# A change to a kernel

A Trainium2 kernel in raw Bass. Each change is traced through the code before it is run; then its result is given, and at the end why.

## The inputs

The reference program's inputs, by name, type and shape:

~~~text
x: float32 [4, 512, 256]
ctx_1024: float32 [4, 512, 256]
g_xattn: float32 [1]
g_ffn: float32 [1]
L0_xattn_Wq: float32 [256, 256]
L0_xattn_bq: float32 [256]
L0_xattn_Wk: float32 [256, 256]
L0_xattn_bk: float32 [256]
L0_xattn_Wv: float32 [256, 256]
L0_xattn_bv: float32 [256]
L0_xattn_Wf: float32 [16, 64]
L0_xattn_bf: float32 [64]
L0_xattn_Wo: float32 [256, 256]
L0_xattn_bo: float32 [256]
L0_ffn_index_b: int32 [512]
L0_ffn_index_t: int32 [512]
L0_ffn_sw1: float32 [128, 256]
L0_ffn_sb1: float32 [128]
L0_ffn_sw2: float32 [128, 256]
L0_ffn_sb2: float32 [128]
L0_ffn_sw3: float32 [256, 128]
L0_ffn_sb3: float32 [256]
L0_ffn_s_ln_g: float32 [128]
L0_ffn_s_ln_b: float32 [128]
L0_ffn_sg_w: float32 [1, 256]
L0_ffn_sg_b: float32 [1]
L0_ffn_eg_w: float32 [8, 256]
L0_ffn_eg_b: float32 [8]
L0_ffn_exp_bias: float32 [8]
L0_ffn_ew1: float32 [8, 128, 256]
L0_ffn_eb1: float32 [8, 128]
L0_ffn_ew2: float32 [8, 128, 256]
L0_ffn_eb2: float32 [8, 128]
L0_ffn_ew3: float32 [8, 256, 128]
L0_ffn_eb3: float32 [8, 256]
L0_ffn_sel_ln_g: float32 [128]
L0_ffn_sel_ln_b: float32 [128]
~~~

## The kernel

This version passes the check below. Parts that the changes do not touch are left out, as marked.

~~~python
from contextlib import ExitStack
import concourse.bass as bass
from concourse import mybir
P = 128
F32 = mybir.dt.float32
F32R = mybir.dt.float32r
BF16 = mybir.dt.bfloat16
I32 = mybir.dt.int32
U32 = mybir.dt.uint32
ALU = mybir.AluOpType
ACT = mybir.ActivationFunctionType
AX_X = mybir.AxisListType.X
LN_EPS = 1e-5
ATT_EPS = 1e-8
def flamingo_block(nc, x, ctx_t, w_q, w_k, w_v, w_o, w_f_diag, rows_a, rows_b, cols, sw12, sw3, w_gate, ew, eb, index,
                   ident, part_mask, out):
    NB, S, D = 4, 512, x.shape[1]
    N = NB * S
    T = S // P
    KD = D // P
    HD, FD = 16, w_f_diag.shape[1] // 8
    PAIRS = D // (2 * HD)
    PG = PAIRS // KD
    H = sw3.shape[0]
    E = w_gate.shape[1] - 1
    EP = E // 2
    MT = index.shape[2]
    M = MT * P
    EC = ew.shape[1]
    ECB = EC // NB
    assert 2 * FD == P and H == P and PG == 4 and T == 4 and MT == 4 and KD == 2 and ECB * NB == EC
    R_BV, R_BF, R_BO, R_GX = 0, D, D + FD, 2 * D + FD
    R_SB, R_GB, R_XB = 0, 2 * H + D, 2 * H + D + E + 1
    C_BQ, C_BK, C_BF, C_SG, C_SB, C_EG, C_EB = 0, 2, 4, 5, 6, 7, 8
    scratch_x1 = nc.dram_tensor("scratch_x1", (N, D), F32).ap()
    scratch_sh = nc.dram_tensor("scratch_sh", (N, D), F32).ap()
    def by_tile(a):
        return a.rearrange("(g p) d -> p g d", p=P)
    def by_k(a):
        return a.rearrange("(k p) n -> p k n", p=P)
    with ExitStack() as ctx:
        def sb(name, shape, dt=F32):
            return ctx.enter_context(nc.sbuf_tensor(name, shape, dt))
        def sb_split(name, shape):
            return sb(name + "_hi", shape, F32R), sb(name + "_lo", shape, F32R)
        def sem(name):
            return ctx.enter_context(nc.semaphore(name))
# ... lines 48 to 80 left out
        qT2 = sb_split("qT", [P, KD, S])
        full = sb("full", [P, KD, S])
        kf = sb("kf", [P, T, PAIRS * P])
        kf_sum = sb("kf_sum", [P, PAIRS * P])
# ... lines 85 to 121 left out
        gidx = sb("gidx", [P, MT], U32)
        sidx = sb("sidx", [P, MT], U32)
        stg = sb("stg", [P, MT, 6])
        mvg = sb("mvg", [P, MT, 2])
        veg = sb("veg", [P, MT])
        nmg = sb("nmg", [P, MT])
        rsg = sb("rsg", [P, MT])
        lg = sb("lg", [P, MT, E + 1])
        sc = sb("sc", [P, MT, E + 1])
        sx = sb("sx", [P, MT, E])
        rank_w = sb("rank_w", [P, MT, E])
        eq = sb("eq", [P, MT, E])
        mx = sb("mx", [P, MT])
        m2 = sb("m2", [P, MT])
        oh = sb("oh", [P, MT, E])
        oh3 = sb("oh3", [P, MT, 3, E], BF16)
        top = sb("top", [P, MT])
        dif = sb("dif", [P, MT])
        swt = sb("swt", [P, 2, MT])
        cw = sb("cw", [P, 2, MT])
        ohT = sb("ohT", [3 * E, MT, P], BF16)
        stm = sb("stm", [P, MT, 6])
        mvm = sb("mvm", [P, MT, 2])
        vem = sb("vem", [P, MT])
        nmm = sb("nmm", [P, MT])
        rsm = sb("rsm", [P, MT])
        bank = [ctx.enter_context(nc.psum_tensor(f"bank{i}", [P, 512], F32)) for i in range(8)]
        down_bank = [bank[n] for n in (5, 6, 7, 5, 6, 7, 5, 6, 0, 1, 2, 3, 5, 6, 7, 0)]
        down_before = [max((v for v in range(u) if down_bank[v] is down_bank[u]), default=None) for u in range(16)]
        def halves(b):
            return b[:].rearrange("p (t d) -> p t d", t=2)
        def quarters(b):
            return b[:].rearrange("p (t d) -> p t d", t=4)
        in_wk, in_ctx_a, in_ctx_b, in_ctx, in_pm, in_wv, in_x0, in_x, in_cols, in_rows, in_id, in_wq, in_wf, in_wo, in_ffn, in_moe, in_wg, in_idx, in_ew = (
            sem(n) for n in ("in_wk", "in_ctx_a", "in_ctx_b", "in_ctx", "in_pm", "in_wv", "in_x0", "in_x", "in_cols", "in_rows", "in_id", "in_wq",
                             "in_wf", "in_wo", "in_ffn", "in_moe", "in_wg", "in_idx", "in_ew"))
        x1_stored, sh_stored, out_stored, xg_in, shg_in, scattered = (
            sem(n) for n in ("x1_stored", "sh_stored", "out_stored", "xg_in", "shg_in", "scattered"))
        consts_ready, tanh_ready, tbo_ready, bf_consts, parts = (
            sem(n) for n in ("consts_ready", "tanh_ready", "tbo_ready", "bf_consts", "parts"))
        st1_ready, mv1_ready, ve_ready = (sem(n) for n in ("st1_ready", "mv1_ready", "ve_ready"))
        x_cur_in, cur_ready, held, pool_held, act_held = (
            sem(n) for n in ("x_cur_in", "cur_ready", "held", "pool_held", "act_held"))
        (w_hi, w_lo, ctx0_hi, ctx_hi, ctx_ready, ew_hi, ew_lo, kT_hi, kT_ready, xnT_hi, xnT_ready, qT_hi, qT_ready,
         aT_hi, aT_ready) = (
            sem(n) for n in ("w_hi", "w_lo", "ctx0_hi", "ctx_hi", "ctx_ready", "ew_hi", "ew_lo", "kT_hi", "kT_ready",
                             "xnT_hi", "xnT_ready", "qT_hi", "qT_ready", "aT_hi", "aT_ready"))
        pe_k, pe_v, pe_xt, pe_q, pe_kf, pe_qf, pe_kv, pe_kvt, pe_den, pe_num, pe_wo = (
            sem(n) for n in ("pe_k", "pe_v", "pe_xt", "pe_q", "pe_kf", "pe_qf", "pe_kv", "pe_kvt", "pe_den", "pe_num", "pe_wo"))
        (xn_ready, xb_ready, v_ready, kf_added, kf_ready, kfs_part, kfs_ready, qf_ready, kvs_ready, kvd_zero, kvd_ready,
         den_ready, rden_ready, at_ready, x1_ready) = (
            sem(n) for n in ("xn_ready", "xb_ready", "v_ready", "kf_added", "kf_ready", "kfs_part", "kfs_ready",
                             "qf_ready", "kvs_ready", "kvd_zero", "kvd_ready", "den_ready", "rden_ready", "at_ready",
                             "x1_ready"))
        st2_ready, mv2_ready = (sem(n) for n in ("st2_ready", "mv2_ready"))
        pe_h, pe_zt, pe_y, rows_lo_ready = (sem(n) for n in ("pe_h", "pe_zt", "pe_y", "rows_lo_ready"))
        last_xn_ready = sem("last_xn_ready")
        (sg_ready, hu_ready, hz_ready, st3_ready, mv3_ready, ve3_ready, rs3_ready,
         zn_ready, z_hi, zT_ready, sh_ready, yo_ready) = (
            sem(n) for n in ("sg_ready", "hu_ready", "hz_ready", "st3_ready",
                             "mv3_ready", "ve3_ready", "rs3_ready", "zn_ready", "z_hi", "zT_ready", "sh_ready",
                             "yo_ready"))
        idx_step, idx_ready, dve_g, rsg_ready, xgn_ready, pe_xgt, xgT_hi, xgT_ready, pe_gate, gate_added, sc_ready = (
            sem(n) for n in ("idx_step", "idx_ready", "dve_g", "rsg_ready", "xgn_ready", "pe_xgt", "xgT_hi", "xgT_ready",
                             "pe_gate", "gate_added", "sc_ready"))
        rank_ready, route_step, dif_ready, swt_ready, oh_ready, oh3_ready, pe_oht, ohT_ready, pe_eb, ebs_ready = (
            sem(n) for n in ("rank_ready", "route_step", "dif_ready", "swt_ready", "oh_ready", "oh3_ready", "pe_oht",
                             "ohT_ready", "pe_eb", "ebs_ready"))
        cw_ready, base_step = sem("cw_ready"), sem("base_step")
        (h_pick, h_two, h_half, y_pick, y_two, y_half, f_step) = (
            sem(n) for n in ("h_pick", "h_two", "h_half", "y_pick", "y_two", "y_half", "f_step"))
        h_sum, y_sum = sem("h_sum"), sem("y_sum")
        (pe_hm, h_part, hs_ready, sgm_ready, dve_m, ve_m_ready, rsm_ready, znm_ready, pe_ztm, zm_hi, zTm_ready,
         pe_ym, y_part, base_ready, fin_ready) = (
            sem(n) for n in ("pe_hm", "h_part", "hs_ready", "sgm_ready", "dve_m", "ve_m_ready", "rsm_ready", "znm_ready",
                             "pe_ztm", "zm_hi", "zTm_ready", "pe_ym", "y_part", "base_ready", "fin_ready"))
        block = ctx.enter_context(nc.Block())
        def row(a, n):
            return rows_sb[:, a:a + n]
        def row2(a, n):
            return rows2_sb[:, a:a + n]
        def col(a):
            return cols_sb[:, a:a + 1]
        def bc(a, n):
            return a.unsqueeze(1).to_broadcast([P, n, a.shape[1]])
        def bcl(a, n):
            return a.unsqueeze(2).to_broadcast([P, a.shape[1], n])
        def staged(n, like):
            a = stage[:, n, :]
            return a.rearrange("p (k n) -> p k n", k=like.shape[1]) if len(like.shape) == 3 else a[:, 0:like.shape[1]]
        SPLITS = [(staged(n, w[0]), w, s_, v) for n, (w, s_, v) in enumerate(
            ((wk2, in_wk, 16), (wv2, in_wv, 16), (wq2, in_wq, 16), (wf2, in_wf, 16), (wo2, in_wo, 16),
             (sw12_2, in_ffn, 32), (sw3_2, in_ffn, 32)))]
        W_K, W_V, W_Q, W_F, W_O, W_SW12, W_SW3 = (n + 1 for n in range(7))
        @block.sync
        def _(sp):
            ctx_v = by_k(ctx_t)
            xv = by_tile(x)
            sp.dma_start(SPLITS[0][0], by_k(w_k)).then_inc(in_wk, 16)
            for k in range(KD):
                sp.dma_start(ctx_sb[:, k, :], ctx_v[:, k, 0:S]).then_inc((in_ctx_a, in_ctx_b)[k], 16)
            sp.dma_start(xs[:, 0:T, :], xv[:, 0:T, :]).then_inc(in_x0, 16)
            for n in range(1, 4):
                src = (w_v, w_q, w_f_diag)[n - 1]
                sp.dma_start(SPLITS[n][0], src if n == 3 else by_k(src)).then_inc(SPLITS[n][2], 16)
            sp.dma_start(rows_sb[:], rows_a.partition_broadcast(P)).then_inc(in_rows, 16)
            sp.dma_start(rows2_sb[:], rows_b.partition_broadcast(P)).then_inc(in_moe, 16)
            sp.dma_start(SPLITS[4][0], by_k(w_o)).then_inc(in_wo, 16)
            sp.dma_start(SPLITS[5][0], by_k(sw12)).then_inc(in_ffn, 16)
            sp.dma_start(SPLITS[6][0], sw3).then_inc(in_ffn, 16)
            for n in range(3):
                sp.dma_start(eb_st[n * E:n * E + E, :], eb).then_inc(in_moe, 16)
            sp.dma_start(xs[:, T:NB * T, :], xv[:, T:NB * T, :]).then_inc(in_x, 16)
            sp.dma_start(ew_st[:], ew[:, 0:ECB, :]).then_inc(in_ew, 16)
            sp.dma_start(wg_sb[:], by_k(w_gate)).then_inc(in_wg, 16)
            s1, s2, o = by_tile(scratch_x1), by_tile(scratch_sh), by_tile(out)
            def load_cur(b):
                sp.dma_start(x_cur[:], xs[:, bass.ds(b * T, T), :]).then_inc(x_cur_in, 16)
            def load_batch(b):
                sp.wait_ge(ctx_ready, b + 1)
                sp.dma_start(ctx_sb[:], ctx_v[:, :, bass.ds(b * S, S)]).then_inc(in_ctx, 16)
                sp.wait_ge(ew_lo, ECB * b)
                sp.dma_start(ew_st[:], ew[:, bass.ds(b * ECB, ECB), :]).then_inc(in_ew, 16)
            def store_x1(b):
                sp.wait_ge(x1_ready, 2 * b + 2)
                sp.dma_start(s1[:, bass.ds(b * T, T), :], x1[:, bass.ds(b * T, T), :]).then_inc(x1_stored, 16)
            sp.wait_ge(in_x, 16)
            load_cur(1)
            with sp.Fori(1, NB - 1) as b:
                load_batch(b)
                sp.wait_ge(xn_ready, 4 * b + 4)
                load_cur(b + 1)
            load_batch(NB - 1)
            store_x1(0)
            sp.wait_ge(xn_ready, 4 * NB)
            load_cur(0)
            with sp.Fori(1, NB) as b:
                store_x1(b)
            with sp.Fori(0, NB) as b:
                sp.wait_ge(sh_ready, 2 * b + 4)
                sp.dma_start(s2[:, bass.ds(b * T, T), :], sh).then_inc(sh_stored, 16)
                sp.wait_ge(yo_ready, 2 * b + 4)
                sp.dma_start(o[:, bass.ds(b * T, T), :], yo).then_inc(out_stored, 16)
            sp.wait_ge(scattered, 16 * MT)
        @block.tensor
        def _(pe):
            def mm3(dst, lhs, rhs, start, stop):
                pe.matmul(dst, lhs[0], rhs[0], start=start, stop=False)
                pe.matmul(dst, lhs[1], rhs[0], start=False, stop=False)
                return pe.matmul(dst, lhs[0], rhs[1], start=False, stop=stop)
            def cut(pair, *at):
                return tuple(a[at] for a in pair)
            ALL = slice(None)
            def tok(t):
                return slice(t * P, (t + 1) * P)
            def transposes(src, dst, k, done):
                for t in range(T):
                    last = pe.transpose(dst[:, t * P:(t + 1) * P], src[:, t, k * P:(k + 1) * P], ident_sb[:])
                last.then_inc(done, 1)
            def rows_t(n, waits, into=(bank[0], bank[1]), last_batch=False):
                if last_batch:
                    pe.wait_ge(last_xn_ready, T)
                else:
                    pe.wait_ge(xn_ready, 4 * n + 4)
                for k in range(KD):
                    if waits:
                        pe.wait_ge(xnT_hi, 2 * n - 1 + k)
                    transposes(xn, into[k], k, pe_xt)
            def out_proj(b, dsts):
                pe.wait_ge(aT_ready, 2 * b + 2)
                for n, dst in enumerate(dsts):
                    for t in (2 * n, 2 * n + 1):
                        for k in range(KD):
                            last = mm3(halves(dst)[:, t % 2, :], cut(aT2, ALL, k, tok(t)), cut(wo2, ALL, k),
                                       k == 0, k == KD - 1)
                    last.then_inc(pe_wo, 1)
            def key_features(b, j):
                t, c = j // 2, j % 2
                mm3(bank[2 + j % 4][:], cut(kT2, ALL, c, tok(t)), cut(wf2, ALL), True, True).then_inc(pe_kf, 1)
            def query_features(b, p):
                if p < 4:
                    pe.wait_ge(kf_added, 8 * b + p + 5)
                else:
                    pe.wait_ge(qf_ready, 8 * b + p - 3)
                mm3(bank[2 + p % 4][:], cut(wf2, ALL, slice((p % PG) * P, (p % PG + 1) * P)), cut(qT2, ALL, p // PG),
                    True, True).then_inc(pe_qf, 1)
# ... lines 308 to 387 left out
                pe.wait_ge(kvd_ready, 2 * b + 2)
                for n in (1, 0):
                    for c in range(KD):
                        if n:
                            pe.wait_ge(qf_ready, 8 * b + 6 + 2 * c)
                        for g in range(PG):
                            last = pe.matmul(bank[2 + 2 * c + n][32 * g:32 * g + 32, :], kvd[:, KD * n + c, g, :],
                                             qf[:, PG * c + g, :], start=True, stop=True)
                        last.then_inc(pe_den if n else pe_num, 1)
            attention(0, True)
            pe.wait_ge(w_lo, W_O)
            with pe.Fori(1, NB) as b:
                attention(b, False)
            def bias(dst, at_):
                pe.matmul(dst, ones3[:], bias3[:, at_:at_ + 256], start=True, stop=False)
            def ffn_up(b, n):
                for t in (2 * n, 2 * n + 1):
                    dst = halves(bank[6 + n])[:, t % 2, :]
                    bias(dst, R_SB)
                    for k in range(KD):
                        last = mm3(dst, cut(ffn_rows2[b], ALL, k, tok(t)), cut(sw12_2, ALL, k), False, k == KD - 1)
                last.then_inc(pe_h, 1)
            def up_again(b):
                if b < NB - 1:
                    pe.wait_ge(xnT_ready, 2 * NB + 2 * b + 2)
                else:
                    pe.wait_ge(rows_lo_ready, KD)
                for n in range(2):
                    pe.wait_ge(hz_ready, 2 * b - 1 + n)
                    ffn_up(b, n)
            def z_t(b):
                if b:
                    pe.wait_ge(z_hi, b)
                pe.wait_ge(zn_ready, 4 * b + 4)
                for t in range(T):
                    last = pe.transpose(bank[4][:, t * P:(t + 1) * P], zn[:, t, :], ident_sb[:])
                last.then_inc(pe_zt, 1)
            def ffn_down(b, halves_=(0, 1)):
                pe.wait_ge(zT_ready, b + 1)
                pe.wait_ge(x1_ready, 2 * NB)
                for n in halves_:
                    pe.wait_ge(sh_ready, 2 * b + 1 + n)
                    pe.wait_ge(yo_ready, 2 * b + 1 + n)
                    for t in (2 * n, 2 * n + 1):
                        dst = halves(bank[2 + n])[:, t % 2, :]
                        bias(dst, R_SB + 2 * H)
                        last = mm3(dst, cut(zT2[b % 2], ALL, tok(t)), cut(sw3_2, ALL), False, True)
                    last.then_inc(pe_y, 1)
            pe.wait_ge(w_lo, W_SW3)
            pe.wait_ge(bf_consts, 3)
            pe.wait_ge(parts, 5)
            pe.wait_ge(xnT_ready, 2 * NB + 2)
            ffn_up(0, 0)
            ffn_up(0, 1)
            rows_t(NB + 1, True)
            rows_t(NB + 2, True)
            out_proj(NB - 1, (bank[2], bank[3]))
            up_again(1)
            z_t(0)
            up_again(2)
            ffn_down(0)
            rows_t(NB + 3, True, last_batch=True)
            z_t(1)
            up_again(3)
            ffn_down(1, (0,))
            z_t(2)
            ffn_down(1, (1,))
            ffn_down(2)
            pe.wait_ge(xgn_ready, 1)
            for k in range(KD):
                transposes(xgn, bank[k], k, pe_xgt)
            z_t(NB - 1)
            pe.wait_ge(xgT_hi, KD)
            pe.wait_ge(in_wg, 16)
            pe.wait_ge(hz_ready, 2 * NB)
            for t in range(MT):
                for k in range(KD):
                    last = pe.matmul(bank[7][:, t * (E + 1):(t + 1) * (E + 1)], full[:, k, t * P:(t + 1) * P],
                                     wg_sb[:, k, :], start=(k == 0), stop=(k == KD - 1))
            last.then_inc(pe_gate, 1)
            def expert_up(t, j):
                if t and j < 2:
                    pe.wait_ge(h_pick, 4 * (t - 1) + 2 * j + 2)
                elif t:
                    pe.wait_ge(h_part, 4 * (t - 1) + 2 * j - 2)
                for k in range(KD):
                    last = mm3(bank[j][:], cut(xgT2, ALL, k, tok(t)), cut(ew2, ALL, k * EP + j), k == 0, k == KD - 1)
                last.then_inc(pe_hm, 1)
            def expert_bias(t):
                if t:
                    pe.wait_ge(ebs_ready, t)
                pe.matmul(bank[7][:], ohT[:, t, :], eb3p[:], start=True, stop=True).then_inc(pe_eb, 1)
            def z_expert_t(t):
                pe.wait_ge(znm_ready, t + 1)
                if t:
                    pe.wait_ge(zm_hi, t)
                else:
                    pe.wait_ge(z_hi, NB)
                pe.transpose(bank[4][:, 0:P], znm[:, t % 2, :], ident_sb[:]).then_inc(pe_ztm, 1)
            def expert_down(t):
                pe.wait_ge(zTm_ready, t + 1)
                for j in range(EP):
                    u = EP * t + j
                    if down_before[u] is not None:
                        before, jb = down_before[u] // EP, down_before[u] % EP
                        if jb < 2:
                            pe.wait_ge(y_pick, 4 * before + 2 * jb + 2)
                        else:
                            pe.wait_ge(y_part, 4 * before + 2 * jb - 2)
                    elif t and j == 0:
                        pe.wait_ge(h_pick, 4 * MT)
                        pe.wait_ge(h_part, 4 * MT)
                    mm3(down_bank[u][:], cut(zTm2, ALL, t % 2), cut(ew2, ALL, KD * EP + j), True, True)\
                        .then_inc(pe_ym, 1)
                    if j == 1 and t + 1 < MT:
                        z_expert_t(t + 1)
            pe.wait_ge(xgT_ready, KD)
            pe.wait_ge(ew_lo, EC)
            for j in range(2):
                expert_up(0, j)
            pe.wait_ge(oh3_ready, 1)
            bank7_bf = bank[7][:].bitcast(BF16)
            for t in range(MT):
                last = pe.transpose(bank7_bf[0:3 * E, t * P:(t + 1) * P], oh3[:, t, :, :].rearrange("p r e -> p (r e)"),
                                    ident_bf[:])
            last.then_inc(pe_oht, 1)
            ffn_down(NB - 1)
            pe.wait_ge(parts, 10)
            pe.wait_ge(ohT_ready, 1)
            expert_bias(0)
            for j in range(2, EP):
                pe.wait_ge(yo_ready, 2 * NB + 1 + j - 2)
                expert_up(0, j)
                expert_bias(j - 1)
            expert_up(1, 0)
            expert_bias(MT - 1)
            for j in range(1, EP):
                expert_up(1, j)
            pe.wait_ge(ebs_ready, MT)
            z_expert_t(0)
            for t in range(MT):
                if t + 2 < MT:
                    for j in range(EP):
                        expert_up(t + 2, j)
                expert_down(t)
        @block.scalar
        def _(act):
            act.sem_inc(sh_ready, 2)
            act.sem_inc(sh_stored, 16)
            def weight_hi(n):
                st, w, s_, v = SPLITS[n]
                act.wait_ge(s_, v)
                act.activation(w[0][:], st, ACT.Copy).then_inc(w_hi, 1)
            def split_evac(dst, m, src, hi_sem, b=None):
                kw = {} if b is None else {"bias": b}
                f = ACT.Copy if b is None else ACT.Identity
                act.activation(dst[0][:, m, :], src[:], f, **kw)
                act.activation(full[:, m, :], src[:], f, **kw).then_inc(hi_sem, 1)
            weight_hi(0)
            for k in range(KD):
                act.wait_ge((in_ctx_a, in_ctx_b)[k], 16)
                act.activation(ctx2[0][:, k, :], ctx_sb[:, k, :], ACT.Copy).then_inc(ctx0_hi, 1)
            for n in range(1, 4):
                weight_hi(n)
            def rows_evac(n, low_taken, total, src=(bank[0], bank[1]), dst=xnT2):
                for k in range(KD):
                    act.wait_ge(pe_xt, 2 * n + 1 + k)
                    act.wait_ge(low_taken, total + k)
                    split_evac(dst, k, src[k], xnT_hi)
            def keys_evac(b, first):
                for m in range(KD):
                    act.wait_ge(pe_k, 2 * b + 1 + m)
                    if not first:
                        act.wait_ge(xnT_ready, 2 * b + 1 + m)
                    split_evac(kT2, m, bank[6 + m], kT_hi, col(C_BK + m))
            def output_hi(b, v_total, between=None):
                act.wait_ge(pe_v, v_total)
                act.sem_inc(act_held, 1)
                for c in range(KD):
                    if c and between is not None:
                        between()
                    act.wait_ge(at_ready, 2 * b + 1 + c)
                    act.activation(aT2[0][:, c, :], at[:, c, :], ACT.Copy).then_inc(aT_hi, 1)
            def expert_hi(b):
                act.wait_ge(in_ew, 16 * b + 16)
                act.sem_inc(act_held, 1)
                for n in range(ECB):
                    act.activation(ew2[0][:, b * ECB + n, :], ew_st[:, n, :], ACT.Copy).then_inc(ew_hi, 1)
            def attention(b, first):
                if first:
# ... lines 578 to 588 left out
                    output_hi(b - 1, 2 * b + 2)
                for m in range(KD):
                    act.wait_ge(pe_q, 2 * b + 1 + m)
                    if first:
                        act.wait_ge(xnT_ready, 1 + m)
                    else:
                        act.wait_ge(kT_ready, 2 * b + 1 + m)
                    split_evac(qT2, m, bank[6 + m], qT_hi, col(C_BQ + m))
                for j in range(2 * T):
                    act.wait_ge(kf_added, 8 * b + j + 1)
                    part = kf[:, j // 2, (j % 2) * 512:(j % 2) * 512 + 512]
                    act.activation(part, part, ACT.Relu).then_inc(kf_ready, 1)
                for p in range(PAIRS):
                    if p == 2:
                        expert_hi(b)
                    if p == 6:
                        act.wait_ge(pe_kv, b + 1)
                        act.activation(kvs[:], quarters(bank[6]), ACT.Copy).then_inc(kvs_ready, 1)
                    act.wait_ge(pe_qf, 8 * b + p + 1)
                    if first and p == 0:
                        act.wait_ge(w_lo, W_SW3)
                    act.activation(qf[:, p, :], bank[2 + p % 4][:], ACT.Relu, bias=col(C_BF)).then_inc(qf_ready, 1)
                rows_evac(b + 1, qT_ready, 2 * b + 1)
                for c in range(KD):
                    act.wait_ge(pe_den, 2 * b + c + 1)
                    if first and c == 0:
                        act.wait_ge(bf_consts, 1)
                    act.activation(at[:, c, :], bank[3 + 2 * c][:], ACT.Identity, bias=att_eps[:]).then_inc(den_ready, 1)
            attention(0, True)
            with act.Fori(1, NB) as b:
                attention(b, False)
            def rows_hi(n):
                for k in range(KD):
                    act.wait_ge(pe_xt, 2 * n + 1 + k)
                    act.activation(ffn_rows2[n - NB][0][:, k, :], bank[k][:], ACT.Copy).then_inc(xnT_hi, 1)
            def gate_sigmoid(b, n, first=False):
                act.wait_ge(pe_h, 2 * b + 1 + n)
                if not first:
                    act.wait_ge(hz_ready, 2 * b)
                act.activation(sg[:, 2 * n:2 * n + 2, :], halves(bank[6 + n])[:, :, 0:H], ACT.Sigmoid).then_inc(sg_ready, 1)
            def z_evac(b):
                act.wait_ge(pe_zt, b + 1)
                act.activation(z_full[b % 2], bank[4][:], ACT.Identity, bias=col(C_SB), scale=col(C_SG))
                act.activation(zT2[b % 2][0], bank[4][:], ACT.Identity, bias=col(C_SB), scale=col(C_SG)).then_inc(z_hi, 1)
            def shared_evac(b, halves_=(0, 1)):
                for n in halves_:
                    act.wait_ge(pe_y, 2 * b + 1 + n)
                    act.wait_ge(sh_stored, 16 * b + 16)
                    act.activation(sh[:, 2 * n:2 * n + 2, :], halves(bank[2 + n]), ACT.Copy).then_inc(sh_ready, 1)
            def first_gates():
                gate_sigmoid(0, 0, True)
                gate_sigmoid(0, 1, True)
                rows_evac(NB + 1, xnT_ready, 2 * NB + 1, dst=kT2)
            output_hi(NB - 1, 2 * NB, first_gates)
            rows_evac(NB + 2, xnT_ready, 2 * NB + 3)
            gate_sigmoid(1, 0)
            gate_sigmoid(1, 1)
            z_evac(0)
            gate_sigmoid(2, 0)
            gate_sigmoid(2, 1)
            rows_hi(NB + 3)
            shared_evac(0)
            z_evac(1)
            gate_sigmoid(3, 0)
            gate_sigmoid(3, 1)
            shared_evac(1, (0,))
            z_evac(2)
            shared_evac(1, (1,))
            shared_evac(NB - 2)
            for k in range(KD):
                act.wait_ge(pe_xgt, k + 1)
                act.activation(full[:, k, :], bank[k][:], ACT.Copy)
                act.activation(xgT2[0][:, k, :], bank[k][:], ACT.Copy).then_inc(xgT_hi, 1)
            z_evac(NB - 1)
            act.wait_ge(gate_added, 1)
            act.activation(sc[:], lg[:], ACT.Sigmoid).then_inc(sc_ready, 1)
            act.wait_ge(pe_oht, 1)
            act.activation(ohT[:], bank[7][:].bitcast(BF16)[0:3 * E, 0:MT * P].rearrange("p (t q) -> p t q", t=MT),
                           ACT.Copy).then_inc(ohT_ready, 1)
            act.wait_ge(dif_ready, 1)
            act.activation(swt[:, 0, :], dif[:], ACT.Sigmoid).then_inc(swt_ready, 1)
            act.activation(swt[:, 1, :], dif[:], ACT.Sigmoid, scale=-1.0).then_inc(swt_ready, 1)
            shared_evac(NB - 1)
            def pick(t, banks, made, dst, free, done):
                if t >= 2:
                    act.wait_ge(free, t - 1)
                for j in range(2):
                    act.wait_ge(made, EP * t + j + 1)
                    for par in range(2):
                        act.activation(dst[t % 2][:, 2 * j + par, :], halves(banks(j))[:, par, :], ACT.Copy,
                                       scale=oh[:, t, 2 * j + par:2 * j + par + 1]).then_inc(done, 1)
            def pick_hidden(t):
                pick(t, lambda j: bank[j], pe_hm, part_h, hs_ready, h_pick)
            def pick_down(t):
                pick(t, lambda j: down_bank[EP * t + j], pe_ym, part_y, fin_ready, y_pick)
            def expert_bias(t):
                act.wait_ge(pe_eb, t + 1)
                act.activation(ebs[:, t, :], bank[7][:], ACT.Copy).then_inc(ebs_ready, 1)
            def expert_gate(t):
                act.wait_ge(hs_ready, t + 1)
                act.activation(sgm[:, t % 2, :], acc_h[:, 2 * (t % 2), 0:H], ACT.Sigmoid).then_inc(sgm_ready, 1)
            def expert_z(t):
                act.wait_ge(pe_ztm, t + 1)
                if t >= 2:
                    act.wait_ge(zTm_ready, t - 1)
                    act.wait_ge(pe_ym, EP * (t - 1))
                act.activation(zfm[:, t % 2, :], bank[4][:, 0:P], ACT.Identity, bias=col(C_EB), scale=col(C_EG))
                act.activation(zTm2[0][:, t % 2, :], bank[4][:, 0:P], ACT.Identity, bias=col(C_EB), scale=col(C_EG))\
                   .then_inc(zm_hi, 1)
            expert_bias(0)
            act.wait_ge(oh_ready, 1)
            pick_hidden(0)
            for t in range(1, MT):
                expert_bias(t)
            expert_gate(0)
            pick_hidden(1)
            expert_z(0)
            for t in range(1, MT):
                expert_gate(t)
                if t + 1 < MT:
                    pick_hidden(t + 1)
                pick_down(t - 1)
                expert_z(t)
            pick_down(MT - 1)
        @block.vector
        def _(dve):
            def low(dst, whole, hi, done):
                return dve.tensor_tensor(dst, whole, hi.bitcast(F32), ALU.subtract).then_inc(done, 1)
            def stats(src, st, mv, n, st_sem, mv_sem, total, by_register):
                for t in range(n):
                    last = dve.bn_stats(st[:, t, :], src(t))
                last.then_inc(st_sem, 1)
                aggregate(st, mv, n, st_sem, mv_sem, total, total, by_register)
            def aggregate(st, mv, n, st_sem, mv_sem, st_total, mv_total, by_register):
                dve.wait_ge(st_sem, st_total)
                if by_register:
                    dve.sem_inc(held, 1)
                for t in range(n):
                    last = dve.bn_aggr(mv[:, t, :], st[:, t, :])
                last.then_inc(mv_sem, 1)
                dve.wait_ge(mv_sem, mv_total)
            def weight_lo(n):
                st, w, s_, v = SPLITS[n]
                dve.wait_ge(w_hi, n + 1)
                low(w[1][:], st, w[0][:], w_lo)
            def x_stats(b):
                stats(lambda t: xs[:, T * b + t, :], st1[:, T * b:T * b + T, :], mv1[:, T * b:T * b + T, :], T,
                      st1_ready, mv1_ready, b + 1, False)
                dve.tensor_scalar(ve[:, T * b:T * b + T], mv1[:, T * b:T * b + T, 1], LN_EPS, None, ALU.add)\
                   .then_inc(ve_ready, 1)
                dve.tensor_scalar(nm[:, T * b:T * b + T], mv1[:, T * b:T * b + T, 0], -1.0, None, ALU.mult)\
                   .then_inc(ve_ready, 1)
            def bf16_parts(whole, dst, m1, m2, count):
                for n, m in enumerate((m1, m2)):
                    dve.tensor_copy(dst, whole).then_inc(parts, 1)
                    dve.wait_ge(parts, count + 2 * n + 1)
                    dve.scalar_tensor_tensor(whole, dst, m, whole, ALU.mult, ALU.add).then_inc(parts, 1)
                    dve.wait_ge(parts, count + 2 * n + 2)
                dve.tensor_copy(dst, whole).then_inc(parts, 1)
# ... lines 748 to 754 left out
            def link(sem_, ins):
                step[0] += 1
                ins.then_inc(sem_, 1)
                dve.wait_ge(sem_, step[0])
# ... lines 759 to 779 left out
            def output_lo(b):
                for c in range(KD):
                    dve.wait_ge(aT_hi, 2 * b + c + 1)
                    low(aT2[1][:, c, :], at[:, c, :], aT2[0][:, c, :], aT_ready)
            def residual(b, srcs):
                for n, src in enumerate(srcs):
                    dve.wait_ge(xb_ready, b + 1)
                    dve.wait_ge(pe_wo, 2 * b + 1 + n)
                    rows = bass.ds(b * T + 2 * n, 2)
                    dve.scalar_tensor_tensor(x1[:, rows, :], halves(src), tanh_g[:, 0:1], xs[:, rows, :], ALU.mult, ALU.add)\
                       .then_inc(x1_ready, 1)
            def x1_stats(b):
                dve.wait_ge(x1_ready, 2 * b + 2)
                dve.sem_inc(held, 1)
                stats(lambda t: x1[:, b * T + t, :], st2, mv2, T, st2_ready, mv2_ready, b + 1, True)
                rows = bass.ds(b * T + NB * T, T)
                dve.tensor_scalar(ve[:, rows], mv2[:, :, 1], LN_EPS, None, ALU.add).then_inc(ve_ready, 1)
                dve.tensor_scalar(nm[:, rows], mv2[:, :, 0], -1.0, None, ALU.mult).then_inc(ve_ready, 1)
                dve.wait_ge(ve_ready, 2 * b + 2 * NB + 2)
# ... lines 799 to 857 left out
            def swiglu(b):
                for n in range(2):
                    two = slice(2 * n, 2 * n + 2)
                    dve.wait_ge(sg_ready, 2 * b + 1 + n)
                    dve.tensor_tensor(hu[:, two, :], halves(bank[6 + n])[:, :, 0:H], sg[:, two, :], ALU.mult)\
                       .then_inc(hu_ready, 1)
                    dve.wait_ge(hu_ready, 2 * b + 1 + n)
                    dve.tensor_tensor(hz[:, two, :], halves(bank[6 + n])[:, :, H:2 * H], hu[:, two, :], ALU.mult)\
                       .then_inc(hz_ready, 1)
            def swiglu_stats(b):
                dve.wait_ge(hz_ready, 2 * b + 2)
                dve.sem_inc(held, 1)
                stats(lambda t: hz[:, t, :], st3, mv3, T, st3_ready, mv3_ready, b + 1, True)
                dve.tensor_scalar(ve3[:], mv3[:, :, 1], LN_EPS, None, ALU.add).then_inc(ve3_ready, 1)
                dve.tensor_scalar(nm3[:], mv3[:, :, 0], -1.0, None, ALU.mult).then_inc(ve3_ready, 1)
            def swiglu_norm(b, first):
                dve.wait_ge(rs3_ready, b + 1)
                dve.wait_ge(ve3_ready, 2 * b + 2)
                if not first:
                    dve.wait_ge(pe_zt, b)
                for t in range(T):
                    dve.tensor_scalar(zn[:, t, :], hz[:, t, :], nm3[:, t:t + 1], rs3[:, t:t + 1], ALU.add, ALU.mult)\
                       .then_inc(zn_ready, 1)
            def last_rows():
                dve.wait_ge(cur_ready, 4 * NB)
                dve.wait_ge(pe_xt, 4 * NB - 2)
                for t in range(T):
                    dve.tensor_scalar(xn[:, t, :], x1[:, (NB - 1) * T + t, :], nm_cur[:, t:t + 1], rs_cur[:, t:t + 1],
                                      ALU.add, ALU.mult).then_inc(last_xn_ready, 1)
            def rows_lo(n):
                for k in range(KD):
                    dve.wait_ge(xnT_hi, 2 * n + 1 + k)
                    rows2 = ffn_rows2[n - NB]
                    low(rows2[1][:, k, :], bank[k][:], rows2[0][:, k, :], rows_lo_ready)
            def shared_out(b, halves_=(0, 1)):
                for n in halves_:
                    dve.wait_ge(sh_ready, 2 * b + 3 + n)
                    dve.wait_ge(out_stored, 16 * b + 16)
                    dve.scalar_tensor_tensor(yo[:, 2 * n:2 * n + 2, :], halves(bank[2 + n]), tanh_g[:, 1:2],
                                             x1[:, bass.ds(b * T + 2 * n, 2), :], ALU.mult, ALU.add).then_inc(yo_ready, 1)
            swiglu(0)
            swiglu_stats(0)
            residual(NB - 1, (bank[2], bank[3]))
            swiglu_norm(0, True)
            swiglu(1)
            x1_stats(NB - 1)
            swiglu_stats(1)
            last_rows()
            swiglu_norm(1, False)
            rows_lo(NB + 3)
            swiglu(2)
            shared_out(0)
            swiglu_stats(2)
            swiglu_norm(2, False)
            swiglu(3)
            shared_out(1, (0,))
            step[0] = 0
            dve.wait_ge(xg_in, 16 * MT)
            for t in range(MT):
                last = dve.bn_stats(stg[:, t, :], xg[:, t, :])
            link(dve_g, last)
            for t in range(MT):
                last = dve.bn_aggr(mvg[:, t, :], stg[:, t, :])
            link(dve_g, last)
            link(dve_g, dve.tensor_scalar(veg[:], mvg[:, :, 1], LN_EPS, None, ALU.add))
            link(dve_g, dve.tensor_scalar(nmg[:], mvg[:, :, 0], -1.0, None, ALU.mult))
            shared_out(1, (1,))
            dve.wait_ge(rsg_ready, 1)
            for t in range(MT):
                last = dve.tensor_scalar(xgn[:, t, :], xg[:, t, :], nmg[:, t:t + 1], rsg[:, t:t + 1], ALU.add, ALU.mult)
            last.then_inc(xgn_ready, 1)
            swiglu_stats(NB - 1)
            swiglu_norm(NB - 1, False)
            shared_out(NB - 2)
            for k in range(KD):
                dve.wait_ge(xgT_hi, k + 1)
                low(xgT2[1][:, k, :], full[:, k, :], xgT2[0][:, k, :], xgT_ready)
            dve.wait_ge(pe_gate, 1)
            dve.tensor_tensor(lg[:], bank[7][:, 0:MT * (E + 1)].rearrange("p (t e) -> p t e", t=MT),
                              bc(row2(R_GB, E + 1), MT), ALU.add).then_inc(gate_added, 1)
            step[0] = 0
            dve.wait_ge(sc_ready, 1)
            dve.wait_ge(rank_ready, E)
            link(route_step, dve.tensor_tensor(sx[:], sc[:, :, 0:E], bc(row2(R_XB, E), MT), ALU.add))
            link(route_step, dve.reduce_max(mx[:], sx[:], AX_X))
            link(route_step, dve.tensor_tensor(eq[:], sx[:], bcl(mx[:], E), ALU.is_equal))
            link(route_step, dve.tensor_tensor(eq[:], eq[:], rank_w[:], ALU.mult))
            link(route_step, dve.reduce_max(m2[:], eq[:], AX_X))
            dve.tensor_tensor(oh[:], eq[:], bcl(m2[:], E), ALU.is_equal).then_inc(oh_ready, 1)
            dve.wait_ge(oh_ready, 1)
            for r in range(3):
                last = dve.tensor_copy(oh3[:, :, r, :], oh[:])
            last.then_inc(oh3_ready, 1)
            link(route_step, dve.tensor_tensor(sx[:], sc[:, :, 0:E], oh[:], ALU.mult))
            link(route_step, dve.reduce_sum(top[:], sx[:], AX_X))
            dve.tensor_tensor(dif[:], top[:], sc[:, :, E], ALU.subtract).then_inc(dif_ready, 1)
            shared_out(NB - 1)
            dve.wait_ge(swt_ready, 2)
            dve.tensor_scalar(cw[:], swt[:], tanh_g[:, 1:2], None, ALU.mult).then_inc(cw_ready, 1)
            def select(t, banks, made, start, acc, done, rest, rest_half, total_sem):
                for j in (2, 3):
                    dve.wait_ge(made, EP * t + j + 1)
                    for par in range(2):
                        src, slot = halves(banks(j))[:, par, :], acc[:, 2 * (t % 2) + par, :]
                        w = oh[:, t, 2 * j + par:2 * j + par + 1]
                        if j == 3:
                            dve.wait_ge(done, 4 * t + par + 1)
                            ins = dve.scalar_tensor_tensor(slot, src, w, slot, ALU.mult, ALU.add)
                        elif par:
                            ins = dve.tensor_scalar(slot, src, w, None, ALU.mult)
                        else:
                            ins = dve.scalar_tensor_tensor(slot, src, w, start, ALU.mult, ALU.add)
                        ins.then_inc(done, 1)
                dve.wait_ge(done, 4 * t + 4)
                even, odd = acc[:, 2 * (t % 2), :], acc[:, 2 * (t % 2) + 1, :]
                dve.tensor_tensor(odd, even, odd, ALU.add).then_inc(total_sem, 1)
                dve.wait_ge(total_sem, t + 1)
                dve.wait_ge(rest_half, t + 1)
                return dve.tensor_tensor(even, odd, rest[t % 2][:, 0, :], ALU.add)
            step[0] = 0
            def expert_hidden(t):
                i, even = t % 2, acc_h[:, 2 * (t % 2), :]
                dve.wait_ge(ebs_ready, t + 1)
                select(t, lambda j: bank[j], pe_hm, ebs[:, t, 0:2 * H], acc_h, h_part, part_h, h_half, h_sum)\
                    .then_inc(hs_ready, 1)
                dve.wait_ge(hs_ready, t + 1)
                dve.wait_ge(sgm_ready, t + 1)
                link(dve_m, dve.tensor_tensor(hum[:, i, :], even[:, 0:H], sgm[:, i, :], ALU.mult))
                link(dve_m, dve.tensor_tensor(hzm[:, i, :], even[:, H:2 * H], hum[:, i, :], ALU.mult))
                link(dve_m, dve.bn_stats(stm[:, t, :], hzm[:, i, :]))
                link(dve_m, dve.bn_aggr(mvm[:, t, :], stm[:, t, :]))
                dve.tensor_scalar(vem[:, t:t + 1], mvm[:, t, 1:2], LN_EPS, None, ALU.add).then_inc(ve_m_ready, 1)
                link(dve_m, dve.tensor_scalar(nmm[:, t:t + 1], mvm[:, t, 0:1], -1.0, None, ALU.mult))
            def expert_norm(t):
                i = t % 2
                dve.wait_ge(rsm_ready, t + 1)
                if t >= 2:
                    dve.wait_ge(pe_ztm, t - 1)
                dve.tensor_scalar(znm[:, i, :], hzm[:, i, :], nmm[:, t:t + 1], rsm[:, t:t + 1], ALU.add, ALU.mult)\
                   .then_inc(znm_ready, 1)
            def combine(t):
                select(t, lambda j: down_bank[EP * t + j], pe_ym, ebs[:, t, 2 * H:2 * H + D], acc_y, y_part,
                       part_y, y_half, y_sum).then_inc(f_step, 1)
                dve.wait_ge(f_step, t + 1)
                dve.wait_ge(base_ready, t + 1)
                dve.scalar_tensor_tensor(fin[:, t, :], acc_y[:, 2 * (t % 2), :], cw[:, 0, t:t + 1], base[:, t, :],
                                         ALU.mult, ALU.add).then_inc(fin_ready, 1)
            for t in range(MT):
                expert_hidden(t)
                if t == 2:
                    combine(0)
                expert_norm(t)
            combine(1)
            combine(MT - 2)
            combine(MT - 1)
        @block.gpsimd
        def _(pool):
            pool.dma_start(idx_i[:], index).then_inc(in_idx, 16)
            pool.dma_start(cols_sb[:], cols).then_inc(in_cols, 16)
            pool.dma_start(ident_sb[:], ident).then_inc(in_id, 16)
            pool.dma_start(pm_sb[:], part_mask).then_inc(in_pm, 16)
            def norm_prepare(n):
                pool.wait_ge(ve_ready, 2 * n + 2)
                pool.sem_inc(pool_held, 1)
                rows = bass.ds(n * T, T)
                pool.tensor_tensor(rs_cur[:], ve[:, rows], neg_half[:, 0:T], ALU.pow).then_inc(cur_ready, 1)
                pool.tensor_tensor(nm_cur[:], nm[:, rows], ones_sb[:, 0:T], ALU.mult).then_inc(cur_ready, 1)
            def norm_rows(n, src):
                pool.wait_ge(cur_ready, 2 * n + 2)
                if src is x_cur:
                    pool.wait_ge(x_cur_in, 16 * n)
                if src is not xs:
                    pool.wait_ge(pe_xt, 2 * n)
                pool.sem_inc(pool_held, 1)
                for t in range(T):
                    pool.tensor_scalar(xn[:, t, :], src[:, t, :], nm_cur[:, t:t + 1], rs_cur[:, t:t + 1],
                                       ALU.add, ALU.mult).then_inc(xn_ready, 1)
                pool.wait_ge(xn_ready, 4 * n + 4)
                pool.sem_inc(pool_held, 1)
            def low(pair, m, b, hi_sem, done):
                pool.wait_ge(hi_sem, 2 * b + 1 + m)
                pool.tensor_tensor(pair[1][:, m, :], full[:, m, :], pair[0][:, m, :].bitcast(F32), ALU.subtract)\
                    .then_inc(done, 1)
            def attention(b, first):
# ... lines 1042 to 1076 left out
            def rs3_pow(b):
                pool.wait_ge(ve3_ready, 2 * b + 2)
                pool.tensor_tensor(rs3[:], ve3[:], neg_half[:, 0:T], ALU.pow).then_inc(rs3_ready, 1)
            def z_low(b):
                pool.wait_ge(z_hi, b + 1)
                pool.tensor_tensor(zT2[b % 2][1], z_full[b % 2], zT2[b % 2][0].bitcast(F32), ALU.subtract).then_inc(zT_ready, 1)
            def rows_low(n):
                for m in range(KD):
                    low(ffn_rows2[n - NB], m, n, xnT_hi, xnT_ready)
            def gather_x1(t):
                pool.indirect_dma_start(xg[:, t, :], None, scratch_x1, bass.IndirectOffsetOnAxis(ap=gidx[:, t:t + 1], axis=0))\
                    .then_inc(xg_in, 16)
            def norm_x1(n):
                norm_rows(n, x1[:, (n - NB) * T:(n - NB) * T + T, :])
# ... lines 1091 to 1113 left out
            def expert_scale(t):
                pool.wait_ge(ve_m_ready, t + 1)
                pool.tensor_tensor(rsm[:, t:t + 1], vem[:, t:t + 1], neg_half[:, 0:1], ALU.pow).then_inc(rsm_ready, 1)
            def z_expert_low(t):
                pool.wait_ge(zm_hi, t + 1)
                pool.tensor_tensor(zTm2[1][:, t % 2, :], zfm[:, t % 2, :], zTm2[0][:, t % 2, :].bitcast(F32),
                                   ALU.subtract).then_inc(zTm_ready, 1)
            def half(t, part, picked, two, done):
                rows = part[t % 2]
                pool.wait_ge(picked, 4 * t + 4)
                pool.tensor_tensor(rows[:, 0:2, :], rows[:, 0:2, :], rows[:, 2:4, :], ALU.add).then_inc(two, 1)
                pool.wait_ge(two, t + 1)
                pool.tensor_tensor(rows[:, 0, :], rows[:, 0, :], rows[:, 1, :], ALU.add).then_inc(done, 1)
            def half_hidden(t):
                half(t, part_h, h_pick, h_two, h_half)
            def half_down(t):
                half(t, part_y, y_pick, y_two, y_half)
            def base_rows(t):
                if t == 0:
                    pool.wait_ge(cw_ready, 1)
                    pool.wait_ge(shg_in, 16 * MT)
                pool.tensor_scalar(base[:, t, :], shg[:, t, :], cw[:, 1, t:t + 1], 0.0, ALU.mult, ALU.add)\
                    .then_inc(base_step, 1)
                pool.wait_ge(base_step, t + 1)
                pool.tensor_tensor(base[:, t, :], base[:, t, :], xg[:, t, :], ALU.add).then_inc(base_ready, 1)
            def scatter(t):
                pool.wait_ge(fin_ready, t + 1)
                if t == 0:
                    pool.wait_ge(out_stored, 16 * NB + 16)
                pool.indirect_dma_start(out, bass.IndirectOffsetOnAxis(ap=sidx[:, t:t + 1], axis=0), fin[:, t, :], None,
                                        bounds_check=N - 1, oob_is_err=False).then_inc(scattered, 16)
            def gather_shared(t):
                pool.indirect_dma_start(shg[:, t, :], None, scratch_sh, bass.IndirectOffsetOnAxis(ap=gidx[:, t:t + 1], axis=0))\
                    .then_inc(shg_in, 16)
# ... lines 1148 to 1176 left out
def kernel(**inputs):
# ... lines 1178 to 1182 left out
    NB, S, D = a["x"].shape
    HD, FD = a["Wf"].shape
    E, H = a["eb1"].shape
    M = a["index_b"].shape[0]
# ... lines 1187 to 1191 left out
    cols = np.stack([a["bq"][:P], a["bq"][P:], a["bk"][:P], a["bk"][P:], np.tile(a["bf"], 2), a["s_ln_g"],
# ... lines 1193 to 1215 left out
    args = [nc.dram_tensor(k, v.shape, mybir.dt.from_np(v.dtype), kind="ExternalInput").ap() for k, v in arrays.items()]
    out = nc.dram_tensor("out", (NB * S, D), F32, kind="ExternalOutput").ap()
# ... lines 1218 to 1221 left out
~~~

## The check

Each version is built for the chip and then run in the instruction-level simulator with its race detector on. The run must end, and the outputs must be finite and agree with the reference within bounds. A version can fail by a data race, a semaphore race, a deadlock, NaN or inf, wrong values, a read of memory that it has not written, or a refusal by the build. The simulator fills memory that was never written with NaN and refuses most reads of bytes that still belong to an earlier tile. The race detector takes semaphore waits and drains, with what follows from them, as order. Queue order serves between TensorE's matmuls and transposes, except in the row-tile case below; on another engine it does not order a compute instruction's write after an earlier compute instruction's read, whatever the distance. It also counts as data races, when nothing orders them, two engines on one PSUM bank and 32-partition quadrant, reads included; two matmuls from different row tiles of one tiling mode into one bank and quadrant; and two Pool instructions in which different Q7 cores both read or both write the same 16 partitions, the cores being counted from each operand's start partition. A wait on an engine's compute instruction covers its earlier compute instructions. Most reads of SBUF or PSUM bytes last written under another tensor's name are refused, padding included.

## Change 1, to the kernel above

~~~diff
--- before.py
+++ after.py
@@ -190,7 +190,7 @@
         cw_ready, base_step = sem("cw_ready"), sem("base_step")
         (h_pick, h_two, h_half, y_pick, y_two, y_half, f_step) = (
             sem(n) for n in ("h_pick", "h_two", "h_half", "y_pick", "y_two", "y_half", "f_step"))
-        h_sum, y_sum = sem("h_sum"), sem("y_sum")
+        h_sum, y_sum, xg_full = sem("h_sum"), sem("y_sum"), sem("xg_full")
         (pe_hm, h_part, hs_ready, sgm_ready, dve_m, ve_m_ready, rsm_ready, znm_ready, pe_ztm, zm_hi, zTm_ready,
          pe_ym, y_part, base_ready, fin_ready) = (
             sem(n) for n in ("pe_hm", "h_part", "hs_ready", "sgm_ready", "dve_m", "ve_m_ready", "rsm_ready", "znm_ready",
@@ -456,8 +456,7 @@
             pe.wait_ge(xgn_ready, 1)
             for k in range(KD):
                 transposes(xgn, bank[k], k, pe_xgt)
-            z_t(NB - 1)
-            pe.wait_ge(xgT_hi, KD)
+            pe.wait_ge(xg_full, KD)
             pe.wait_ge(in_wg, 16)
             pe.wait_ge(hz_ready, 2 * NB)
             for t in range(MT):
@@ -465,6 +464,7 @@
                     last = pe.matmul(bank[7][:, t * (E + 1):(t + 1) * (E + 1)], full[:, k, t * P:(t + 1) * P],
                                      wg_sb[:, k, :], start=(k == 0), stop=(k == KD - 1))
             last.then_inc(pe_gate, 1)
+            z_t(NB - 1)
             def expert_up(t, j):
                 if t and j < 2:
                     pe.wait_ge(h_pick, 4 * (t - 1) + 2 * j + 2)
@@ -657,11 +657,12 @@
             shared_evac(NB - 2)
             for k in range(KD):
                 act.wait_ge(pe_xgt, k + 1)
-                act.activation(full[:, k, :], bank[k][:], ACT.Copy)
+                act.activation(full[:, k, :], bank[k][:], ACT.Copy).then_inc(xg_full, 1)
+            for k in range(KD):
                 act.activation(xgT2[0][:, k, :], bank[k][:], ACT.Copy).then_inc(xgT_hi, 1)
-            z_evac(NB - 1)
             act.wait_ge(gate_added, 1)
             act.activation(sc[:], lg[:], ACT.Sigmoid).then_inc(sc_ready, 1)
+            z_evac(NB - 1)
             act.wait_ge(pe_oht, 1)
             act.activation(ohT[:], bank[7][:].bitcast(BF16)[0:3 * E, 0:MT * P].rearrange("p (t q) -> p t q", t=MT),
                            ACT.Copy).then_inc(ohT_ready, 1)
@@ -928,13 +929,14 @@
             last.then_inc(xgn_ready, 1)
             swiglu_stats(NB - 1)
             swiglu_norm(NB - 1, False)
-            shared_out(NB - 2)
             for k in range(KD):
+                dve.wait_ge(xg_full, k + 1)
                 dve.wait_ge(xgT_hi, k + 1)
                 low(xgT2[1][:, k, :], full[:, k, :], xgT2[0][:, k, :], xgT_ready)
             dve.wait_ge(pe_gate, 1)
             dve.tensor_tensor(lg[:], bank[7][:, 0:MT * (E + 1)].rearrange("p (t e) -> p t e", t=MT),
                               bc(row2(R_GB, E + 1), MT), ALU.add).then_inc(gate_added, 1)
+            shared_out(NB - 2, (0,))
             step[0] = 0
             dve.wait_ge(sc_ready, 1)
             dve.wait_ge(rank_ready, E)
@@ -951,6 +953,7 @@
             link(route_step, dve.tensor_tensor(sx[:], sc[:, :, 0:E], oh[:], ALU.mult))
             link(route_step, dve.reduce_sum(top[:], sx[:], AX_X))
             dve.tensor_tensor(dif[:], top[:], sc[:, :, E], ALU.subtract).then_inc(dif_ready, 1)
+            shared_out(NB - 2, (1,))
             shared_out(NB - 1)
             dve.wait_ge(swt_ready, 2)
             dve.tensor_scalar(cw[:], swt[:], tanh_g[:, 1:2], None, ALU.mult).then_inc(cw_ready, 1)
~~~

### Trace

1. Hunks in order.
- New semaphore `xg_full`.
- TensorE: `z_t(NB - 1)` (bank 4, `zn`, `pe_zt`) moves behind the gate matmuls (bank 7), which now wait on `xg_full` ≥ 2 instead of `xgT_hi` ≥ 2.
- ScalarE: both `full` copies come first and increment `xg_full`. The `xgT2[0]` copies of banks 0 and 1 follow. `z_evac(3)` moves behind the `sc` sigmoid.
- VectorE: `shared_out(2)` leaves its place, and an `xg_full` wait is added. `shared_out(2, (0,))` follows `lg`.
- VectorE: `shared_out(2, (1,))` follows `dif`, ahead of `shared_out(3)`.

2. `xg_full`. For k = 0, 1, ScalarE waits on `pe_xgt` ≥ 1, 2 and raises `xg_full` to 1, 2. TensorE reads `full` after 2, and VectorE reads `full[:, k, :]` after k+1. The `xgT2[0]` copies stand behind both `pe_xgt` waits. Are banks 0 and 1 rewritten too early? `expert_up(0, j)` stands behind `xgT_ready` ≥ 2, which follows `xgT_hi` ≥ 2, so both reads are covered. One added semaphore brings the printed names to about 130.

3. `z_t(3)`. It keeps its waits `z_hi` ≥ 3 and `zn_ready` ≥ 16. `z_evac(2)` and `swiglu_norm(3)` both precede the gate stage on their engines, so no cycle arises here. `z_evac(3)` waits on `pe_zt` ≥ 4, which TensorE gives right after `pe_gate`. Bank 4 is next written by `z_expert_t(0)`, behind `z_hi` ≥ 4.

4. `yo_ready` count. `ffn_down(b)` waits on `yo_ready` ≥ 2b+1+n, and `shared_out` increments once per half. For b = 0 the waits are 1 and 2 before any `shared_out` can run, so a pre-increment of 2 is needed, like `act.sem_inc(sh_ready, 2)`. That line is left out, as is the Pool call order. The printed constants agree with it: Sync stores batch b at 2b+4, and `expert_up(0, 2)` waits on 2·4+1 = 9, which is 2+6+1, the first half of `shared_out(3)`. So `shared_out(2, (0,))` gives 7 and `shared_out(2, (1,))` gives 8.

5. Does moving `shared_out(2)` close a cycle? `ffn_down(3)` needs `yo_ready` ≥ 7, then ≥ 8.
- TensorE order: gate matmuls, `z_t(3)`, `expert_up(0, 0..1)`, the `oh3` transposes, `ffn_down(3)`.
- VectorE order: `lg`, half 0 (7), routing, `oh3_ready`, `dif_ready`, half 1 (8), `shared_out(3)`.
- Both halves need `sh_ready` ≥ 7, 8 from `shared_evac(2)`, which precedes the `xg_full` copies on ScalarE.
- They also need `out_stored` ≥ 48. Sync stores batch 1 after `sh_ready` ≥ 6 and `yo_ready` ≥ 6, both reached earlier.
- ScalarE after `sc`: `z_evac(3)`, `pe_oht`, `dif_ready`, then `shared_evac(3)` on `pe_y` ≥ 7 and `sh_stored` ≥ 64.
- `sh_stored` ≥ 64 is the batch-2 `sh` store, issued at `sh_ready` ≥ 8 before Sync waits on `yo_ready` ≥ 8.
- `shared_out(3)` needs `out_stored` ≥ 64, which follows `yo_ready` = 8.

Nothing before half 1 depends on `ffn_down(3)`, so the printed chain ends. `zT_ready` ≥ 4 comes from Pool's `z_low(3)` after `z_hi` = 4. `z_evac(3)` needs from Pool only what precedes the gate, such as `rsg_ready`, `rs3_ready` and the gathers. `rank_ready` is waited on after `sc_ready` and does not hold it back.

6. Banks 2 and 3. VectorE reads bank 2+n after `sh_ready` ≥ 7+n, which is after ScalarE's read. TensorE's next write to them is in `ffn_down(3)`, behind `yo_ready` ≥ 7+n. The gate uses bank 7 and `expert_up(0, 0..1)` uses banks 0 and 1, so nothing collides with the delayed reads.

7. `yo` and buffers that may share storage. Half 1 of batch 2 writes `yo[:, 2:4]` after `out_stored` ≥ 48, and batch 3 writes after 64. `yo`, `sh`, `z_full`, `zT2` and `xgT2` are declared in left-out lines, so sharing cannot be checked. The printed lines show one lost edge: `z_evac(3)` used to precede `gate_added` on ScalarE, and `shared_out(2)` used to precede the `xgT2[1]` writes. `z_evac(3)` overwrites `zT2[1]`, last read by `ffn_down(1)`; `pe_zt` ≥ 4 covers those earlier matmuls. It also overwrites `z_full[1]`, read by `z_low(1)`; `ffn_down(1)` waited on `zT_ready` ≥ 2, which carries through the same wait.

8. Bank 7 and `full`. The gate matmuls keep `hz_ready` ≥ 8, covering VectorE's reads of bank 7. ScalarE's read in `gate_sigmoid(3, 1)` precedes through `sg_ready` ≥ 8. The removed `z_t(3)` waits guarded only bank 4 and `zn`. The `oh3` transposes overwrite bank 7 after `oh3_ready`, which covers the `lg` read. `lg` is read by ScalarE after `gate_added`.

9. Semaphore order. `xg_full` has one incrementing engine. `yo_ready` keeps its half-by-half order 7, 8, 9, 10 on VectorE, and `pe_zt` and `z_hi` keep theirs.

10. Forecast. No printed fault was found. The riskiest new access is the delayed read of bank 3 in `shared_out(NB - 2, (1,))` against the bias matmul of `ffn_down(3)`, closed by `pe.wait_ge(yo_ready, 2 * b + 1 + n)` at 8. The version should pass.

Verdict before the run: it passes the check (chance of passing: 82 in 100).

### Result

The version passed the check.

## Why change 1 passed

A near version deadlocked:

~~~text
DeadlockException: Deadlock detected!
simulate(): machine quiescent with 24 timeline(s) still parked — deadlock:
  core 0 I-1505: parked on SemWait { wait: SyncWait { sync_type: semaphore, id: 183, ant_name: Some("pe_y"), wait_mode: sem_ge_imm, wait_value: Some(8), wait_reg: None }, receive_overhead_ns: 4 }
  core 0 I-160: parked on SemWait { wait: SyncWait { sync_type: semaphore, id: 197, ant_name: Some("yo_ready"), wait_mode: sem_ge_reg, wait_value: None, wait_reg: Some("SP_tmp_149") }, receive_overhead_ns: 0 }
[cut]
~~~

From that version to this one:

~~~diff
--- before.py
+++ after.py
@@ -661,7 +661,7 @@
             for k in range(KD):
                 act.activation(xgT2[0][:, k, :], bank[k][:], ACT.Copy).then_inc(xgT_hi, 1)
-            z_evac(NB - 1)
             act.wait_ge(gate_added, 1)
             act.activation(sc[:], lg[:], ACT.Sigmoid).then_inc(sc_ready, 1)
+            z_evac(NB - 1)
             act.wait_ge(pe_oht, 1)
             act.activation(ohT[:], bank[7][:].bitcast(BF16)[0:3 * E, 0:MT * P].rearrange("p (t q) -> p t q", t=MT),
@@ -954,4 +954,5 @@
             link(route_step, dve.reduce_sum(top[:], sx[:], AX_X))
             dve.tensor_tensor(dif[:], top[:], sc[:, :, E], ALU.subtract).then_inc(dif_ready, 1)
+            shared_out(NB - 2, (1,))
             shared_out(NB - 1)
             dve.wait_ge(swt_ready, 2)
~~~

The fragile place is the `yo_ready` count after `shared_out(NB - 2)` is split. The rule comes from the code: `ffn_down(3)` waits `pe.wait_ge(yo_ready, 2 * b + 1 + n)` at 7 and 8, and each `shared_out` half adds one. With the pre-increment of 2 that the printed waits imply (its line is left out), batches 0 and 1 give 6 and `shared_out(NB - 2, (0,))` gives 7.

The line `shared_out(NB - 2, (1,))` gives 8. It needs only `sh_ready` ≥ 8 and `out_stored` ≥ 48, neither of which depends on `ffn_down(3)`.

The near version lacks that line. There `yo_ready` stops at 7, so the second half of `ffn_down(3)` never runs and `pe_y` stops at 7. That matches I-1505, parked on `pe_y` ≥ 8, likely ScalarE in `shared_evac(NB - 1)`. I-160 waits on `yo_ready` by register `SP_tmp_149`, likely Sync's `sp.wait_ge(yo_ready, 2 * b + 4)` at b = 2, value 8. VectorE's `shared_out(NB - 1)` cannot supply the increment: it needs `out_stored` ≥ 64, the store behind that wait. In the kernel before the change, the whole `shared_out(NB - 2)` gave both 7 and 8. The passing version was not run on a chip.

The trace in hindsight. Step 5 decided it by placing half 1 (`yo_ready` = 8) ahead of `shared_out(3)`, free of `ffn_down(3)`.

Step 2 is false in "brings the printed names to about 130": with `xg_full` the printed semaphore names number 146. Step 7 is false in "show one lost edge": it then names two, `z_evac(3)` before `gate_added` and `shared_out(2)` before the `xgT2[1]` writes.

Step 4 rested on the left-out pre-increments, step 5 on the left-out Pool order, step 7 on left-out declarations. The pass settles these for the simulator, and the near version's wait on `pe_y` at 8 fits the count of step 4.

To carry over. When a step that increments a counting semaphore once per half is split and moved, check that every half is still issued. Recount the semaphore against each wait, and confirm that no moved half stands behind a wait that depends on its own increment.
